# A change to a kernel

A Trainium2 kernel in raw Bass. Each change is traced through the code before it is run; then its result is given, and at the end why.

## The inputs

From the reference program:

~~~python
kernel_name = 'mk_xattn_seq_d4_seqx_r8_0faa02'
~~~

The reference program's inputs, by name, type and shape:

~~~text
x: float32 [8, 128, 256]
ctx_2048: float32 [8, 128, 256]
mask_BxS2_bf1: bool [8, 128]
mask_Bx1xSxS2_ff0: float32 [8, 1, 128, 128]
L0_xattn_w_q: float32 [256, 256]
L0_xattn_w_k: float32 [256, 256]
L0_xattn_w_v: float32 [256, 256]
L0_xattn_w_o: float32 [256, 256]
L0_xattn_alpha: float32 []
L1_xattn_ln1_w: float32 [256]
L1_xattn_ln1_b: float32 [256]
L1_xattn_q_w: float32 [256, 256]
L1_xattn_q_b: float32 [256]
L1_xattn_k_w: float32 [256, 256]
L1_xattn_k_b: float32 [256]
L1_xattn_v_w: float32 [256, 256]
L1_xattn_v_b: float32 [256]
L1_xattn_cproj_w: float32 [256, 256]
L1_xattn_cproj_b: float32 [256]
L1_xattn_ln2_w: float32 [256]
L1_xattn_ln2_b: float32 [256]
L1_xattn_fc_w: float32 [256, 1024]
L1_xattn_fc_b: float32 [1024]
L1_xattn_proj_w: float32 [1024, 256]
L1_xattn_proj_b: float32 [256]
L2_xattn_Wq: float32 [256, 256]
L2_xattn_bq: float32 [256]
L2_xattn_Wk: float32 [256, 64]
L2_xattn_bk: float32 [64]
L2_xattn_Wv: float32 [256, 64]
L2_xattn_bv: float32 [64]
L2_xattn_Wo: float32 [256, 256]
L2_xattn_bo: float32 [256]
L2_xattn_gamma: float32 [256]
L2_xattn_beta: float32 [256]
L3_xattn_ln1_scale: float32 [256]
L3_xattn_ln1_offset: float32 [256]
L3_xattn_wq1: float32 [256, 2048]
L3_xattn_bq1: float32 [2048]
L3_xattn_wk1: float32 [256, 2048]
L3_xattn_bk1: float32 [2048]
L3_xattn_wv1: float32 [256, 2048]
L3_xattn_bv1: float32 [2048]
L3_xattn_wo1: float32 [2048, 256]
L3_xattn_bo1: float32 [256]
L3_xattn_bias_k1: float32 [1, 1, 16, 128]
L3_xattn_bias_v1: float32 [1, 1, 16, 128]
L3_xattn_ln2_scale: float32 [256]
L3_xattn_ln2_offset: float32 [256]
L3_xattn_wq2: float32 [256, 2048]
L3_xattn_bq2: float32 [2048]
L3_xattn_wk2: float32 [256, 2048]
L3_xattn_bk2: float32 [2048]
L3_xattn_wv2: float32 [256, 2048]
L3_xattn_bv2: float32 [2048]
L3_xattn_wo2: float32 [2048, 256]
L3_xattn_bo2: float32 [256]
L3_xattn_bias_k2: float32 [1, 1, 16, 128]
L3_xattn_bias_v2: float32 [1, 1, 16, 128]
L3_xattn_ln_mlp_scale: float32 [256]
L3_xattn_ln_mlp_offset: float32 [256]
L3_xattn_w_fc1: float32 [256, 1024]
L3_xattn_b_fc1: float32 [1024]
L3_xattn_w_fc2: float32 [1024, 256]
L3_xattn_b_fc2: float32 [256]
~~~

## The kernel

This version passes the check below. Parts that the changes do not touch are left out, as marked.

~~~python
import concourse.bass as bass
from concourse import mybir
from contextlib import ExitStack
F32 = mybir.dt.float32
R32 = mybir.dt.float32r
U8 = mybir.dt.uint8
ALU = mybir.AluOpType
ACT = mybir.ActivationFunctionType
AX_X = mybir.AxisListType.X
P = 128
D = 256
KT = D // P
NB = 4
HALVES = 2
B = NB * HALVES
# ... lines 16 to 23 left out
HG3 = 2
T3 = P + 2
GROUPS3 = [(0, 3), (3, 6), (6, 8)]
# ... lines 27 to 35 left out
def place(stack):
    at, n = {}, 0
    for name, rows in stack:
        at[name] = n
# ... lines 40 to 52 left out
    return sum(f[1] for f in fills[:n])
def read_by(fills, n, engine):
    return sum(engine in f[1] for f in fills[:n])
def products(pe, out, left, right, begin, end):
    (lh, ll), (rh, rl) = left, right
    pe.matmul(out, lh, rh, start=begin, stop=False)
    pe.matmul(out, ll, rh, start=False, stop=False)
    return pe.matmul(out, lh, rl, start=False, stop=end)
def network(nc, a, out):
    ctx = ExitStack()
    with ctx:
        def sb(name, shape, dt=F32, where=ctx):
            return where.enter_context(nc.sbuf_tensor(name, shape, dt))
        banks = [ctx.enter_context(nc.psum_tensor(f"bank{i}", [P, 512], F32)) for i in range(8)]
        Sb, Tb, Ab, Ob = banks[0:2], banks[2:4], banks[4:6], banks[6:8]
# ... lines 68 to 85 left out
        def row(name):
# ... lines 87 to 89 left out
        def pair(t, *idx):
            return t[(slice(None), 0) + idx], t[(slice(None), 1) + idx]
# ... lines 92 to 121 left out
        sem = lambda n: ctx.enter_context(nc.semaphore(n))
# ... lines 123 to 134 left out
        with nc.Block() as block:
# ... lines 136 to 153 left out
            def _(act):
# ... lines 155 to 166 left out
                for i, name in enumerate(ROWS):
                    act.dma_start(rows[:, i, :], a[name][None, :].broadcast_to([P, D])).then_inc(rows_loaded, 16)
                act.dma_start(bv2[:, :], a["L2_xattn_bv"][None, :].broadcast_to([P, 64])).then_inc(rows_loaded, 16)
                act.dma_start(alpha[:, :], a["L0_xattn_alpha"][None, :].broadcast_to([P, 1])).then_inc(rows_loaded, 16)
                for n in range(3):
                    act.wait_ge(loaded[n], 16)
                    nc.scalar.activation(w0[n][:, 0], stage[n][:, :, :], ACT.Copy).then_inc(high0, 1)
                act.wait_ge(wo_turned, 1)
                nc.scalar.activation(w0[3][:, 0], Ab[0][:, :].rearrange("p (k n) -> p k n", k=KT), ACT.Copy).then_inc(wo_high, 1)
                for n, (full, dst) in enumerate(((Sb[0], m0w), (Sb[1], v0w))):
                    act.wait_ge(m_full, n + 1)
                    nc.scalar.activation(dst[:, 0], full[:, :].rearrange("p (k n) -> p k n", k=KT), ACT.Copy).then_inc(m_high, 1)
                for n in range(7):
# ... lines 180 to 185 left out
                    nc.scalar.activation((w1 + w2)[n][:, 0], stage1[n][:, :, :], ACT.Copy).then_inc(high1, 1)
                act.wait_ge(wv2_loaded, 16)
                nc.scalar.activation(w2v[:, 0], stage_v[:, :, :], ACT.Copy).then_inc(high1, 1)
                act.wait_ge(fc_loaded, 16)
                nc.scalar.activation(fcw[:, 0], stage_fc[:, :, :], ACT.Copy).then_inc(high1, 1)
                act.wait_ge(pj_loaded, 16)
                nc.scalar.activation(pjw[:, 0], stage_pj[:, :, :], ACT.Copy).then_inc(high1, 1)
# ... lines 193 to 206 left out
            def _(dve):
# ... lines 208 to 214 left out
                for n in range(3):
                    dve.wait_ge(high0, n + 1)
                    nc.vector.tensor_tensor(w0[n][:, 1], stage[n][:, :, :], w0[n][:, 0].bitcast(F32), ALU.subtract).then_inc(low0, 1)
                dve.wait_ge(wo_high, 1)
                nc.vector.tensor_tensor(w0[3][:, 1], Ab[0][:, :].rearrange("p (k n) -> p k n", k=KT),
                                        w0[3][:, 0].bitcast(F32), ALU.subtract).then_inc(wo_low, 1)
# ... lines 221 to 278 left out
        sem = lambda n: ctx.enter_context(nc.semaphore(n))
        S = {n: sem(n) for n in (
            "c_loaded", "x_loaded", "mask1_loaded", "mask2_loaded", "T_full", "A_full", "S_full", "O_full",
            "T_act", "T_dve", "A_act", "A_dve", "S_sub", "O_read", "P_ready", "pv_done",
            "km_high", "km_low", "norm_ready", "var_ready", "rstd_ready", "x_biased", "g_ready", "g_high",
            "g_low", "g_used", "masks_ready", "vstep", "x_out")}
# ... lines 285 to 309 left out
        def split_high(act, dst, n):
            for kt in range(KT):
                act.wait_ge(S["T_full"], n + kt + 1)
                nc.scalar.activation(dst[:, 0, kt, :], Tb[(n + kt) % 2][:, :], ACT.Copy).then_inc(S["T_act"], 1)
        def split_low(dve, dst, n):
            for kt in range(KT):
                dve.wait_ge(S["T_act"], n + kt + 1)
                nc.vector.tensor_tensor(dst[:, 1, kt, :], Tb[(n + kt) % 2][:, :], dst[:, 0, kt, :].bitcast(F32),
                                        ALU.subtract).then_inc(S["T_dve"], 1)
# ... lines 319 to 348 left out
        def A_low(dve, dst, n, bias=None):
            for mt in range(KT):
# ... lines 351 to 357 left out
                i.then_inc(S["A_dve"], 1)
        def attend_pe(pe, L):
            G = L["G"]
            def scores(i):
# ... lines 362 to 369 left out
                bank = Sb[n % 2][:, :].rearrange("p (h t) -> p h t", h=4)
# ... lines 371 to 385 left out
                    last = nc.tensor.transpose(Tb[n % 2][:, h * P:(h + 1) * P], E[:, (L["S"] + i) % EXPS, h, :], ident[:, :])
                last.then_inc(S["T_full"], 1)
            def values(i):
                hg, b = divmod(i, NB)
                o_n, w = L["O"] + hg, L["hd"] + 1
                pe.wait_ge(S["T_act"], L["T"] + i + 1)
                if b == 0:
                    pe.wait_ge(S["O_read"], o_n - 1)
                bank = Ob[o_n % 2][:, 0:NB * 4 * w].rearrange("p (b h d) -> p b h d", b=NB, h=4)
# ... lines 395 to 397 left out
                last.then_inc(S["pv_done"], 1)
# ... lines 399 to 414 left out
        def evict_probs(act, s, t):
            act.wait_ge(S["T_full"], t + 1)
            if s >= 2:
                act.wait_ge(S["pv_done"], s - 1)
            nc.scalar.activation(PT[:, s % 2], Tb[t % 2][:, :].rearrange("p (h t) -> p h t", h=4), ACT.Copy).then_inc(S["T_act"], 1)
        def soften(dve, s, t):
            bank = Sb[s % 2][:, :].rearrange("p (h t) -> p h t", h=4)
            dve.wait_ge(S["S_full"], s + 1)
            nc.vector.tensor_reduce(mx[:, s % EXPS], bank, AX_X, ALU.max).then_inc(S["vstep"], 1)
# ... lines 424 to 427 left out
            nc.vector.tensor_tensor(E[:, s % EXPS], bank, mx[:, s % EXPS, :, None].broadcast_to([P, 4, P]),
                                    ALU.subtract).then_inc(S["S_sub"], 1)
# ... lines 430 to 448 left out
        def attend_dve(dve, L):
            w = L["hd"] + 1
            def normalise(hg):
                o_n = L["O"] + hg
                dve.wait_ge(S["pv_done"], L["S"] + NB * (hg + 1))
                dve.wait_ge(S["O_read"], o_n)
                bank = Ob[o_n % 2][:, 0:NB * 4 * w].rearrange("p (b h d) -> p b h d", b=NB, h=4)
                nc.vector.reciprocal(r1[:, :, :], bank[:, :, :, w - 1]).then_inc(S["vstep"], 1)
# ... lines 457 to 461 left out
            dve.wait_ge(S["A_dve"], read_by(A_FILLS, L["kfill"] + KT, "V"))
# ... lines 463 to 472 left out
        def norm(dve, src, dst, nb, w):
# ... lines 474 to 481 left out
            for b in range(nb):
                nc.vector.scalar_tensor_tensor(out=dst[:, b], in0=src(b), scalar=mv[:, b, 0:1], in1=w,
                                               op0=ALU.subtract, op1=ALU.mult).then_inc(S["vstep"], 1)
# ... lines 485 to 487 left out
        def power(pool, n, nb, eps):
            pool.wait_ge(S["var_ready"], nb * n)
            nc.gpsimd.tensor_scalar(var[:, 0:nb], mv[:, 0:nb, 1], eps, 1.0, ALU.add, ALU.mult).then_inc(S["pool_step"], 1)
# ... lines 491 to 495 left out
        def mlp_pe(pe, fills, n, o_n):
# ... lines 497 to 503 left out
            def down(m):
# ... lines 505 to 508 left out
                for b in range(NB):
                    bank = Ob[(o_n + b // 2) % 2][:, (b % 2) * D:(b % 2 + 1) * D]
# ... lines 511 to 521 left out
        def mlp_act(act, fills, n, func, bias):
            for m in range(MT):
# ... lines 524 to 527 left out
                nc.scalar.activation(g[:, m % 2], Ab[(n + m) % 2][:, :], func, bias=col(bias, m)).then_inc(S["A_act"], 1)
                act.wait_ge(S["A_act"], read_by(fills, n + m + 1, "A"))
                nc.scalar.activation(gT[:, m % 2, 0], g[:, m % 2], ACT.Copy).then_inc(S["g_high"], 1)
        def mlp_dve(dve):
            for m in range(MT):
                dve.wait_ge(S["g_high"], m + 1)
                nc.vector.tensor_tensor(gT[:, m % 2, 1], g[:, m % 2], gT[:, m % 2, 0].bitcast(F32), ALU.subtract).then_inc(S["g_low"], 1)
        def mlp_add(dve, o_n):
            dve.wait_ge(S["g_used"], MT)
            for f in range(2):
                nc.vector.tensor_tensor(xh[:, 2 * f:2 * f + 2], Ob[(o_n + f) % 2][:, :].rearrange("p (b d) -> p b d", b=2),
                                        xh[:, 2 * f:2 * f + 2], ALU.add).then_inc(S["O_read"], 1)
        fT = {n: first(T_FILLS, n) for n in ("c", "x", "p0", "z1", "ctx1", "z2", "x2", "ctx2")}
        fA = {n: first(A_FILLS, n) for n in ("q0", "v0", "k1", "v1", "q1", "o1", "k2", "v2", "fc", "q2", "o2")}
        with nc.Fori(0, HALVES) as half:
            with nc.Block() as block:
                @block.sync
                def _(sp):
                    sp.dma_start(o[:, :, :], a["ctx_2048"][bass.ds(half * NB, NB)].rearrange("b t d -> t b d")).then_inc(S["c_loaded"], 16)
                    sp.dma_start(xh[:, :, :], a["x"][bass.ds(half * NB, NB)].rearrange("b t d -> t b d")).then_inc(S["x_loaded"], 16)
                    sp.dma_start(mask1b[:, :], a["mask_BxS2_bf1"][bass.ds(half * NB, NB)].rearrange("b t -> (b t)")[None, :]).then_inc(S["mask1_loaded"], 16)
                    sp.dma_start(mask2f[:, :, :], a["mask_Bx1xSxS2_ff0"][bass.ds(half * NB, NB)].rearrange("b o q t -> q (b o) t")).then_inc(S["mask2_loaded"], 16)
                @block.tensor
                def _(pe):
# ... lines 552 to 560 left out
                    pe.wait_ge(S["A_dve"], 2)
# ... lines 562 to 574 left out
                    pe.wait_ge(S["A_dve"], read_by(A_FILLS, fA["v0"] + 2, "V"))
                    for b in range(NB):
# ... lines 577 to 579 left out
                        last.then_inc(S["O_full" if b < NB - 1 else "pv_done"], 1)
# ... lines 581 to 586 left out
                    pe.wait_ge(S["A_dve"], read_by(A_FILLS, fA["q1"] + KT, "V"))
# ... lines 588 to 607 left out
                    pe.wait_ge(S["A_dve"], read_by(A_FILLS, fA["q2"] + KT, "V"))
# ... lines 609 to 644 left out
                def _(pool):
# ... lines 646 to 648 left out
                    nc.gpsimd.tensor_tensor(xh[:, :, :], xh[:, :, :], row("L1_xattn_cproj_b")[:, None, :].broadcast_to([P, NB, D]),
                                            ALU.add).then_inc(S["x_biased"], 1)
# ... lines 651 to 655 left out
                    nc.gpsimd.tensor_tensor(xh[:, :, :], xh[:, :, :], row("L1_xattn_proj_b")[:, None, :].broadcast_to([P, NB, D]),
                                            ALU.add).then_inc(S["x_biased"], 1)
# ... lines 658 to 662 left out
                    nc.gpsimd.tensor_tensor(xh[:, :, :], xh[:, :, :], row("L2_xattn_bo")[:, None, :].broadcast_to([P, NB, D]),
                                            ALU.add).then_inc(S["x_biased"], 1)
# ... lines 665 to 668 left out
                def _(dve):
                    steps[0] = norms[0] = 0
                    dve.wait_ge(S["mask1_loaded"], 16)
                    nc.vector.tensor_scalar(key_mask[0:1, :], mask1b[:, :], 1.0, BIG, ALU.subtract, ALU.mult).then_inc(S["masks_ready"], 1)
# ... lines 673 to 675 left out
                    nc.vector.tensor_tensor(mask2[:, 1], mask2f[:, :, :], mask2[:, 0].bitcast(F32), ALU.subtract).then_inc(S["masks_ready"], 1)
# ... lines 677 to 679 left out
                    for f in range(2):
                        n = fA["v0"] + f
                        dve.wait_ge(S["A_full"], n + 1)
                        nc.vector.tensor_copy(v0[:, 2 * f:2 * f + 2, 0:D], Ab[n % 2][:, :].rearrange("p (b d) -> p b d", b=2)).then_inc(S["A_dve"], 1)
                    soften(dve, 0, fT["p0"])
                    A_low(dve, kT, fA["k1"], "L1_xattn_k_b")
                    for f in range(2):
                        n = fA["v1"] + f
                        dve.wait_ge(S["A_full"], n + 1)
                        nc.vector.tensor_tensor(v1[:, 2 * f:2 * f + 2, :, 0:16], Ab[n % 2][:, :].rearrange("p (b h d) -> p b h d", b=2, d=16),
                                                row("L1_xattn_v_b").rearrange("p (h d) -> p h d", d=16)[:, None].broadcast_to([P, 2, 16, 16]),
                                                ALU.add).then_inc(S["A_dve"], 1)
                    for b in range(NB):
                        if b < NB - 1:
                            dve.wait_ge(S["O_full"], b + 1)
                        else:
                            dve.wait_ge(S["pv_done"], 1)
# ... lines 697 to 703 left out
                        nc.vector.scalar_tensor_tensor(out=xh[:, b], in0=Ob[b % 2][:, 0:D], scalar=r0[:, b:b + 1], in1=xh[:, b],
                                                       op0=ALU.mult, op1=ALU.add).then_inc(S["O_read"], 1)
                    dve.wait_ge(S["O_read"], NB)
                    norm(dve, lambda b: xh[:, b], z, NB, row("L1_xattn_ln1_w"))
                    for b in range(NB):
                        nc.vector.scalar_tensor_tensor(out=z[:, b], in0=z[:, b], scalar=rstd[:, b:b + 1], in1=row("L1_xattn_ln1_b"),
                                                       op0=ALU.mult, op1=ALU.add).then_inc(S["norm_ready"], 1)
# ... lines 711 to 715 left out
                    for f in range(2):
                        n = fA["o1"] + f
                        dve.wait_ge(S["A_full"], n + 1)
                        nc.vector.tensor_tensor(xh[:, 2 * f:2 * f + 2], Ab[n % 2][:, :].rearrange("p (b d) -> p b d", b=2),
                                                xh[:, 2 * f:2 * f + 2], ALU.add).then_inc(S["A_dve"], 1)
                    dve.wait_ge(S["A_dve"], read_by(A_FILLS, fA["o1"] + 2, "V"))
                    dve.wait_ge(S["T_full"], fT["z1"] + KT)
                    norm(dve, lambda b: xh[:, b], z, NB, row("L1_xattn_ln2_w"))
                    for b in range(NB):
                        nc.vector.scalar_tensor_tensor(out=z[:, b], in0=z[:, b], scalar=rstd[:, b:b + 1], in1=row("L1_xattn_ln2_b"),
                                                       op0=ALU.mult, op1=ALU.add).then_inc(S["norm_ready"], 1)
# ... lines 727 to 730 left out
                    nc.vector.tensor_tensor(v2[:, :, :, 0:8], Ab[n % 2][:, 0:NB * 64].rearrange("p (b h d) -> p b h d", b=NB, d=8),
                                            bv2[:, :].rearrange("p (h d) -> p h d", d=8)[:, None].broadcast_to([P, NB, 8, 8]),
                                            ALU.add).then_inc(S["A_dve"], 1)
# ... lines 734 to 742 left out
                    for f in range(2):
                        n = fA["o2"] + f
                        dve.wait_ge(S["A_full"], n + 1)
                        nc.vector.tensor_tensor(xh[:, 2 * f:2 * f + 2], Ab[n % 2][:, :].rearrange("p (b d) -> p b d", b=2),
                                                xh[:, 2 * f:2 * f + 2], ALU.add).then_inc(S["A_dve"], 1)
                    dve.wait_ge(S["A_dve"], read_by(A_FILLS, fA["o2"] + 2, "V"))
                    dve.wait_ge(S["T_full"], fT["z2"] + KT)
                    norm(dve, lambda b: xh[:, b], z, NB, row("L2_xattn_gamma"))
                    for b in range(NB):
                        nc.vector.scalar_tensor_tensor(out=x_all[:, bass.ds(half * NB + b, 1), :], in0=z[:, b:b + 1], scalar=rstd[:, b:b + 1],
                                                       in1=row("L2_xattn_beta")[:, None, :], op0=ALU.mult, op1=ALU.add).then_inc(S["x_out"], 1)
            for each in S.values():
                nc.sync.sem_clear(each)
            nc.all_engine_barrier()
        s3 = ExitStack()
        cT3 = sb("cT3", [P, 2, KT, B * P], R32, s3)
        hT3 = sb("hT3", [P, 2, KT, B * P], R32, s3)
        t3 = ExitStack()
        c3 = sb("c3", [P, B, D], F32, t3)
        z3 = sb("z3", [P, B, D], F32, t3)
        t3.close()
        wst = [sb(f"wst_{n}", [P, KT, HG3 * P], F32, s3) for n in "qkv"]
        wo_st = sb("wo_st", [P, HG3, D], F32, s3)
        w3 = [sb(f"w3_{n}", [P, 2, KT, HG3 * P], R32, s3) for n in "qkv"]
        wo3 = sb("wo3", [P, 2, HG3, D], R32, s3)
        v_row = sb("v_row", [P, HG3 * P], F32, s3)
        bias_v_row = sb("bias_v_row", [P, HG3 * P], F32, s3)
        qT3 = sb("qT3", [P, 2, 2, B * P], R32, s3)
        kT3 = sb("kT3", [P, 2, 2, B, T3], R32, s3)
        vf = sb("vf", [P, 2, 2, HG3 * P], F32, s3)
        v3 = sb("v3", [P, 2, B, HG3 * P], R32, s3)
        E3 = sb("E3", [P, EXPS, 3, T3], F32, s3)
        PT3 = sb("PT3", [P, 2, 2, 3 * P], R32, s3)
        ctxT3 = sb("ctxT3", [P, 2, HG3, B * P], R32, s3)
        mx3 = sb("mx3", [P, EXPS, 3], F32, s3)
        nm3 = sb("nm3", [P, EXPS, 3], F32, s3)
        sum3 = sb("sum3", [P, EXPS, 3], F32, s3)
# ... lines 780 to 798 stand in the diff
            if isinstance(p, int) and p == PAIRS:
                return FINISH
            if isinstance(p, int) and p == 0:
                return [w for w in PASS if w[1] != -1]
            if isinstance(p, int) and p == PAIRS - 1:
                return [w for w in PASS if w[1] != 1]
# ... lines 805 to 824 stand in the diff
            with eng.Fori(1, PAIRS - 1) as p:
                do(p)
            do(PAIRS - 1)
            do(PAIRS)
        def reached(eng, sem, value):
            if not isinstance(value, int) or value > 0:
                eng.wait_ge(sem, value)
        sem = lambda n: ctx.enter_context(nc.semaphore(f"{n}3"))
        N = {n: sem(n) for n in (
            "wq_loaded", "wk_loaded", "wv_loaded", "wo_loaded", "rows_loaded", "rowb_loaded", "w_high", "w_low", "wo_high", "wo_low",
            "v_row_ready", "A_full", "A_act", "A_dve", "bias_high", "bias_low", "v_high", "v_low",
            "S_full", "max_ready", "nm_ready", "exp_done", "r_ready", "P_ready", "T_full", "T_act", "T_dve", "pv_done",
            "ctx_high", "ctx_low", "act_apart", "pool_apart")}
        def attention3(att):
# ... lines 839 to 843 left out
            with nc.Block() as block:
                @block.sync
                def _(sp):
                    if att == 0:
                        sp.dma_start(c3[:, :, :], a["ctx_2048"].rearrange("b t d -> t b d")).then_inc(S["c_loaded"], 16)
                @block.tensor
                def _(pe):
                    for n, (what, f) in enumerate(turns):
                        if (what, f) == ("c", 0):
                            pe.wait_ge(S["c_loaded"], 16)
                        if (what, f) == ("h", 0):
                            pe.wait_ge(S["norm_ready"], B)
# ... lines 856 to 865 left out
                def _(act):
                    for n, (what, f) in enumerate(turns):
# ... lines 868 to 870 left out
                        nc.scalar.activation(dst[:, 0, kt, half * TOK:(half + 1) * TOK], Tb[n % 2][:, :], ACT.Copy).then_inc(S["T_act"], 1)
                @block.gpsimd
                def _(pool):
                    psteps[0] = 0
                    power(pool, 1, B, LN_EPS)
                    pool.wait_ge(S["norm_ready"], B)
                    nc.gpsimd.tensor_tensor(x_all[:, :, :], x_all[:, :, :], row(bo)[:, None, :].broadcast_to([P, B, D]), ALU.add)
                @block.vector
                def _(dve):
                    steps[0] = norms[0] = 0
                    norm(dve, lambda b: x_all[:, b], z3, B, row(ln_w))
                    for b in range(B):
                        nc.vector.scalar_tensor_tensor(out=z3[:, b], in0=z3[:, b], scalar=rstd[:, b:b + 1], in1=row(ln_b),
                                                       op0=ALU.mult, op1=ALU.add).then_inc(S["norm_ready"], 1)
                    for n, (what, f) in enumerate(turns):
                        kt, half = divmod(f, 2)
                        dst = cT3 if what == "c" else hT3
                        part = (kt, slice(half * TOK, (half + 1) * TOK))
                        dve.wait_ge(S["T_act"], n + 1)
                        nc.vector.tensor_tensor(dst[:, 1, part[0], part[1]], Tb[n % 2][:, :],
                                                dst[:, 0, part[0], part[1]].bitcast(F32), ALU.subtract).then_inc(S["T_dve"], 1)
            for n in ("c_loaded", "T_full", "T_act", "T_dve", "vstep", "var_ready", "rstd_ready", "norm_ready", "pool_step"):
                nc.sync.sem_clear(S[n])
            nc.all_engine_barrier()
            def const(kind, p, h):
                return cols[:, kind, bass.ds(p * HG3 + h, 1)]
            with nc.Block() as block:
                @block.sync
# ... lines 899 to 908 stand in the diff
                    def load_out(p):
                        reached(sp, N["wo_low"], p * 1)
                        sp.dma_start(wo_st[:, :, :], a[names["wo"]][bass.ds(p * HG3 * P, HG3 * P), :].rearrange("(h p) n -> p h n", p=P)
                                     ).then_inc(N["wo_loaded"], 16)
                    load_pair(0)
                    load_out(0)
                    load_pair(1)
                    with sp.Fori(1, PAIRS - 1) as p:
                        load_out(p)
                        load_pair(p + 1)
                    load_out(PAIRS - 1)
                @block.gpsimd
                def _(pool):
                    def do(p):
                        for step in steps_of(p):
                            what, dp, h, j = step
                            if what == "row":
                                pool.wait_ge(N["rows_loaded"], (p + 2) * 16)
                                pool.wait_ge(N["rowb_loaded"], (p + 2) * 16)
                                nc.gpsimd.tensor_tensor(v_row[:, :], v_row[:, :], bias_v_row[:, :], ALU.subtract).then_inc(N["v_row_ready"], 1)
                            elif what == "WO":
                                pool.wait_ge(N["wo_loaded"], (p + 1) * 16)
                                if not (isinstance(p, int) and p == 0):
                                    pool.wait_ge(N["A_full"], fill3(p, ("out", -1, 0, NB - 1))[1] + 1)
                                pool.sem_inc(N["pool_apart"], 1)
# ... lines 934 to 940 stand in the diff
                                e = E3[:, g_ % EXPS, 0:nb, 0:P]
                                nc.gpsimd.tensor_tensor(e, e, rs3[:, g_ % EXPS, 0:nb, None].broadcast_to([P, nb, P]),
                                                        ALU.mult).then_inc(N["P_ready"], 1)
                    passes(pool, do)
                @block.scalar
                def _(act):
                    def do(p):
# ... lines 948 to 957 stand in the diff
                                bank, n = fill3(p, step)
                                act.wait_ge(N["A_full"], n + 1)
                                reached(act, N["S_full"], (p + dp) * NG + (3 * h - 3))
                                act.sem_inc(N["act_apart"], 1)
                                c = const(0 if what == "q" else 1, p + dp, h)
                                if what == "q":
                                    nc.scalar.activation(qT3[:, h, 0, j * TOK:(j + 1) * TOK], Ab[bank][:, :], ACT.Identity,
                                                         bias=c).then_inc(N["A_act"], 1)
                                else:
                                    nc.scalar.activation(kT3[:, h, 0, j * NB:(j + 1) * NB, 0:P],
                                                         Ab[bank][:, :].rearrange("p (b t) -> p b t", b=NB), ACT.Identity,
# ... lines 969 to 976 stand in the diff
                                act.wait_ge(N["nm_ready"], p * NG + (g_ + 1))
                                reached(act, N["T_full"], p * NG + (g_ - EXPS + 1))
                                reached(act, N["r_ready"], p * NG + (g_ - EXPS + 1))
                                for b in range(GROUPS3[j][1] - GROUPS3[j][0]):
                                    last = nc.scalar.activation(E3[:, g_ % EXPS, b, 0:P + 1], Sb[g_ % 2][:, b * T3:b * T3 + P + 1], ACT.Exp,
                                                                scale=SCALE3, bias=nm3[:, g_ % EXPS, b:b + 1],
                                                                accum_out=sum3[:, g_ % EXPS, b:b + 1])
                                last.then_inc(N["exp_done"], 1)
                            elif what == "T":
                                g_ = 3 * h + j
                                w = (GROUPS3[j][1] - GROUPS3[j][0]) * P
                                act.wait_ge(N["T_full"], (p + dp) * NG + (g_ + 1))
                                reached(act, N["pv_done"], (p + dp) * NG + (g_ - 1))
                                nc.scalar.activation(PT3[:, g_ % 2, 0, 0:w], Tb[g_ % 2][:, 0:w], ACT.Copy).then_inc(N["T_act"], 1)
                            elif what == "PV" and j >= 1:
                                act.wait_ge(N["pv_done"], (p + dp) * NG + (3 * h + j + 1))
                                if (h, j) == (0, 1) and not (isinstance(p, int) and p == 0):
                                    act.wait_ge(N["A_full"], fill3(p, ("out", -1, 0, NB - 1))[1] + 1)
                                act.sem_inc(N["act_apart"], 1)
                                nc.scalar.activation(ctxT3[:, 0, h, (j - 1) * TOK:j * TOK], Ob[j - 1][:, :], ACT.Identity,
                                                     bias=const(3, p + dp, h)).then_inc(N["ctx_high"], 1)
                    passes(act, do)
                @block.vector
                def _(dve):
                    def do(p):
                        pending = []
                        def settle(keep=0):
                            while len(pending) > keep:
                                g_, nb = pending.pop(0)
                                dve.wait_ge(N["exp_done"], p * NG + (g_ + 1))
                                reached(dve, N["P_ready"], p * NG + (g_ - EXPS + 1))
# ... lines 1008 to 1017 stand in the diff
                                dve.wait_ge(N["A_act"], high3(p, step))
                                c = const(0 if what == "q" else 1, p + dp, h)
                                if what == "q":
                                    high, low, full = (qT3[:, h, 0, j * TOK:(j + 1) * TOK], qT3[:, h, 1, j * TOK:(j + 1) * TOK], Ab[bank][:, :])
                                else:
                                    high, low = kT3[:, h, 0, j * NB:(j + 1) * NB, 0:P], kT3[:, h, 1, j * NB:(j + 1) * NB, 0:P]
                                    full = Ab[bank][:, :].rearrange("p (b t) -> p b t", b=NB)
                                nc.vector.scalar_tensor_tensor(out=low, in0=full, scalar=c, in1=high.bitcast(F32), op0=ALU.add,
                                                               op1=ALU.subtract).then_inc(N["A_dve"], 1)
                                if what == "k" and j == 1:
                                    key = const(2, p + dp, h).broadcast_to([P, B])
                                    nc.vector.tensor_copy(kT3[:, h, 0, :, P], key).then_inc(N["bias_high"], 1)
                                    dve.wait_ge(N["bias_high"], (p + dp) * HG3 + (h + 1))
                                    nc.vector.tensor_tensor(kT3[:, h, 1, :, P], key, kT3[:, h, 0, :, P].bitcast(F32),
                                                            ALU.subtract).then_inc(N["bias_low"], 1)
                            elif what == "v":
# ... lines 1034 to 1047 stand in the diff
                                dve.wait_ge(N["S_full"], p * NG + (g_ + 1))
                                bank = Sb[g_ % 2][:, 0:nb * T3].rearrange("p (b t) -> p b t", b=nb)[:, :, 0:P + 1]
                                nc.vector.tensor_reduce(mx3[:, g_ % EXPS, 0:nb], bank, AX_X, ALU.max).then_inc(N["max_ready"], 1)
                                dve.wait_ge(N["max_ready"], p * NG + (g_ + 1))
# ... lines 1052 to 1058 stand in the diff
                                dve.wait_ge(N["T_act"], (p + dp) * NG + (g_ + 1))
                                nc.vector.tensor_tensor(PT3[:, g_ % 2, 1, 0:w], Tb[g_ % 2][:, 0:w], PT3[:, g_ % 2, 0, 0:w].bitcast(F32),
                                                        ALU.subtract).then_inc(N["T_dve"], 1)
                            elif what == "PV" and j >= 1:
                                dve.wait_ge(N["ctx_high"], (p + dp) * NC + (2 * h + j))
                                nc.vector.scalar_tensor_tensor(
                                    out=ctxT3[:, 1, h, (j - 1) * TOK:j * TOK], in0=Ob[j - 1][:, :], scalar=const(3, p + dp, h),
                                    in1=ctxT3[:, 0, h, (j - 1) * TOK:j * TOK].bitcast(F32), op0=ALU.add,
                                    op1=ALU.subtract).then_inc(N["ctx_low"], 1)
                            elif what == "out":
                                bank, n = fill3(p, step)
                                dve.wait_ge(N["A_full"], n + 1)
                                nc.vector.tensor_tensor(x_all[:, 2 * j:2 * j + 2], Ab[bank][:, :].rearrange("p (b d) -> p b d", b=2),
                                                        x_all[:, 2 * j:2 * j + 2], ALU.add).then_inc(N["A_dve"], 1)
                        settle()
                    passes(dve, do)
                @block.tensor
                def _(pe):
                    def do(p):
                        for step in steps_of(p):
                            what, dp, h, j = step
                            if what in ("q", "k", "v", "out"):
                                bank, n = fill3(p, step)
                                reached(pe, N["A_dve"], n - 1)
# ... lines 1083 to 1095 stand in the diff
                                        last = products(pe, Ab[bank][:, e * HG3 * P:(e + 1) * HG3 * P],
                                                        pair(cT3, kt, slice(b * P, (b + 1) * P)), pair(w3[2], kt), kt == 0, kt == KT - 1)
                                last.then_inc(N["A_full"], 1)
                            elif what == "S":
                                g_ = 3 * h + j
                                reached(pe, N["exp_done"], p * NG + (g_ - 1))
                                if j == 0:
# ... lines 1103 to 1109 stand in the diff
                                    last = products(pe, Sb[g_ % 2][:, e * T3:(e + 1) * T3],
                                                    (qT3[:, h, 0, b * P:(b + 1) * P], qT3[:, h, 1, b * P:(b + 1) * P]),
                                                    (kT3[:, h, 0, b], kT3[:, h, 1, b]), True, True)
                                last.then_inc(N["S_full"], 1)
                            elif what == "T":
                                g_ = 3 * h + j
                                reached(pe, N["T_dve"], (p + dp) * NG + (g_ - 1))
                                pe.wait_ge(N["P_ready"], (p + dp) * NG + (g_ + 1))
                                for e in range(GROUPS3[j][1] - GROUPS3[j][0]):
                                    last = nc.tensor.transpose(Tb[g_ % 2][:, e * P:(e + 1) * P], E3[:, g_ % EXPS, e, 0:P], ident[:, :])
                                last.then_inc(N["T_full"], 1)
# ... lines 1121 to 1128 stand in the diff
                                    e = b - GROUPS3[j][0]
                                    last = products(pe, Ob[b // NB][:, (b % NB) * P:(b % NB + 1) * P],
                                                    (v3[:, 0, b, h * P:(h + 1) * P], v3[:, 1, b, h * P:(h + 1) * P]),
                                                    (PT3[:, g_ % 2, 0, e * P:(e + 1) * P], PT3[:, g_ % 2, 1, e * P:(e + 1) * P]), True, True)
                                last.then_inc(N["pv_done"], 1)
                            elif what == "out":
                                if j == 0:
                                    pe.wait_ge(N["wo_low"], p * 1)
                                pe.wait_ge(N["ctx_low"], p * NC + (j // 2 - 1))
                                for e in range(2):
                                    b = 2 * j + e
                                    for hh in range(HG3):
                                        last = products(pe, Ab[bank][:, e * D:(e + 1) * D], pair(ctxT3, hh, slice(b * P, (b + 1) * P)),
                                                        pair(wo3, hh), hh == 0, hh == HG3 - 1)
# ... lines 1143 to 1148 left out
        with nc.Block() as block:
            @block.scalar
            def _(act):
                for i, name in enumerate(ROWS3):
                    act.dma_start(rows[:, i, :], a[name][None, :].broadcast_to([P, D])).then_inc(rows_in, 16)
# ... lines 1154 to 1164 left out
        sem = lambda n: ctx.enter_context(nc.semaphore(n))
        fc_in, pj_in, split3 = sem("fc_in"), sem("pj_in"), sem("split3")
        with nc.Block() as block:
            @block.sync
            def _(sp):
                sp.dma_start(fc_st[:, :, :], a["L3_xattn_w_fc1"].rearrange("(k p) n -> p k n", p=P)).then_inc(fc_in, 16)
                sp.dma_start(pj_st[:, :, :], a["L3_xattn_w_fc2"].rearrange("(m p) n -> p m n", p=P)).then_inc(pj_in, 16)
            @block.scalar
            def _(act):
                act.wait_ge(fc_in, 16)
                nc.scalar.activation(fcw[:, 0], fc_st[:, :, :], ACT.Copy).then_inc(split3, 1)
                act.wait_ge(pj_in, 16)
                nc.scalar.activation(pjw[:, 0], pj_st[:, :, :], ACT.Copy).then_inc(split3, 1)
# ... lines 1178 to 1185 left out
        with nc.Fori(0, HALVES) as half:
            with nc.Block() as block:
                @block.vector
                def _(dve):
# ... lines 1190 to 1193 left out
                    for b in range(NB):
                        nc.vector.scalar_tensor_tensor(out=z[:, b], in0=z[:, b], scalar=rstd[:, b:b + 1], in1=row("L3_xattn_ln_mlp_offset"),
                                                       op0=ALU.mult, op1=ALU.add).then_inc(S["norm_ready"], 1)
# ... lines 1197 to 1201 left out
                def _(pool):
# ... lines 1203 to 1205 left out
                    nc.gpsimd.tensor_tensor(xh[:, :, :], xh[:, :, :], row("L3_xattn_b_fc2")[:, None, :].broadcast_to([P, NB, D]),
                                            ALU.add).then_inc(S["x_biased"], 1)
# ... lines 1208 to 1219 left out
                def _(sp):
                    sp.wait_ge(S["O_read"], 2)
                    sp.dma_start(out[bass.ds(half * NB, NB)].rearrange("b t d -> t b d"), xh[:, :, :]).then_inc(S["stored"], 16)
                    sp.wait_ge(S["stored"], 16)
# ... lines 1224 to 1242 left out
~~~

## The check

Each version is built for the chip and then run in the instruction-level simulator with its race detector on. The run must end, and the outputs must be finite and agree with the reference within bounds. A version can fail by a data race, a semaphore race, a deadlock, NaN or inf, wrong values, a read of memory that it has not written, or a refusal by the build. The simulator fills memory that was never written with NaN and refuses most reads of bytes that still belong to an earlier tile. The race detector takes semaphore waits and drains, with what follows from them, as order. Queue order serves between TensorE's matmuls and transposes, except in the row-tile case below; on another engine it does not order a compute instruction's write after an earlier compute instruction's read, whatever the distance. It also counts as data races, when nothing orders them, two engines on one PSUM bank and 32-partition quadrant, reads included; two matmuls from different row tiles of one tiling mode into one bank and quadrant; and two Pool instructions in which different Q7 cores both read or both write the same 16 partitions, the cores being counted from each operand's start partition. A wait on an engine's compute instruction covers its earlier compute instructions. Most reads of SBUF or PSUM bytes last written under another tensor's name are refused, padding included.

## Change 1, to the kernel above

~~~diff
--- before.py
+++ after.py
@@ -780,19 +780,21 @@
         rs3 = sb("rs3", [P, EXPS, 3], F32, s3)
         s3.close()
         SCALE3 = float(P) ** -0.5
-        PASS = [("T", -1, 1, 2), ("PV", -1, 1, 1), ("S", 0, 0, 0), ("q", 0, 1, 0), ("S", 0, 0, 1), ("q", 0, 1, 1), ("PV", -1, 1, 2),
-                ("v", 0, 0, 0), ("v", 0, 0, 1), ("v", 0, 0, 2), ("v", 0, 0, 3), ("W", 1, 0, 0), ("T", 0, 0, 0), ("S", 0, 0, 2),
-                ("out", -1, 0, 0), ("out", -1, 0, 1), ("T", 0, 0, 1), ("PV", 0, 0, 0), ("out", -1, 0, 2), ("out", -1, 0, 3),
-                ("W", 1, 2, 0), ("T", 0, 0, 2), ("k", 0, 1, 0), ("WO", 0, 0, 0), ("PV", 0, 0, 1), ("k", 0, 1, 1), ("PV", 0, 0, 2), ("S", 0, 1, 0),
-                ("W", 1, 1, 0), ("S", 0, 1, 1), ("q", 1, 0, 0), ("q", 1, 0, 1), ("T", 0, 1, 0), ("S", 0, 1, 2), ("row", 1, 0, 0), ("k", 1, 0, 0),
-                ("T", 0, 1, 1), ("PV", 0, 1, 0), ("k", 1, 0, 1)]
-        HEAD_START = [("W", 1, 0, 0), ("W", 1, 2, 0), ("W", 1, 1, 0), ("row", 1, 0, 0)] + [w for w in PASS if w[1] == 1 and w[0] in "qk"]
+        PASS = [("S", 0, 0, 0), ("q", 0, 1, 0), ("P", 0, 0, 0), ("T", -1, 1, 2), ("q", 0, 1, 1), ("PV", -1, 1, 1), ("W", 1, 0, 0), ("v", 0, 0, 1),
+                ("S", 0, 0, 1), ("v", 0, 0, 2), ("P", 0, 0, 1), ("T", 0, 0, 0), ("k", 0, 1, 0), ("PV", -1, 1, 2), ("v", 0, 0, 3),
+                ("S", 0, 0, 2), ("k", 0, 1, 1), ("P", 0, 0, 2), ("T", 0, 0, 1), ("W", 1, 1, 0), ("out", -1, 0, 0), ("PV", 0, 0, 0), ("W", 1, 2, 0),
+                ("out", -1, 0, 1),
+                ("S", 0, 1, 0), ("out", -1, 0, 2), ("P", 0, 1, 0), ("T", 0, 0, 2), ("out", -1, 0, 3), ("row", 1, 0, 0), ("PV", 0, 0, 1), ("WO", 0, 0, 0),
+                ("S", 0, 1, 1), ("q", 1, 0, 0), ("P", 0, 1, 1), ("T", 0, 1, 0), ("q", 1, 0, 1), ("PV", 0, 0, 2), ("k", 1, 0, 0),
+                ("S", 0, 1, 2), ("k", 1, 0, 1), ("P", 0, 1, 2), ("T", 0, 1, 1), ("PV", 0, 1, 0), ("v", 1, 0, 0)]
+        HEAD_START = [("W", 1, n, 0) for n in range(3)] + [("row", 1, 0, 0)] + [w for w in PASS if w[1] == 1 and w[0] in "qkv"]
         FINISH = [w for w in PASS if w[1] == -1]
         PAIRS = H3 // HG3
         FILLS = [w for w in PASS if w[0] in ("q", "k", "v", "out")]
         A_READS = [w for w in FILLS if w[0] in ("q", "k")]
-        NF, NG, NC = len(FILLS), 3 * HG3, 2 * HG3
-        AHEAD = 4
+        NF, NG, NC, NV = len(FILLS), 3 * HG3, 2 * HG3, B // 2
+        AHEAD = sum(w[1] == 1 for w in FILLS)
+        OUTS = NF - sum(w[0] != "out" for w in FILLS)
         def steps_of(p):
             if isinstance(p, int) and p == -1:
                 return HEAD_START
@@ -805,20 +807,18 @@
             return PASS
         def fill3(p, step):
             if isinstance(p, int) and p == -1:
-                at = [w for w in HEAD_START if w[0] in "qk"].index(step)
-                return at % 2, at
+                return FILLS.index(step) % 2, [w for w in HEAD_START if w[0] in "qkv"].index(step)
             at = FILLS.index(step)
             if isinstance(p, int) and p == 0:
                 outs = sum(w[0] == "out" for w in FILLS[:at])
                 return at % 2, AHEAD + at - outs
             if isinstance(p, int) and p == PAIRS:
-                at = [w for w in FINISH if w[0] == "out"].index(step)
-                return at % 2, NF * PAIRS - AHEAD + at
-            return at % 2, p * NF + at
+                return at % 2, NF * PAIRS - OUTS + [w for w in FINISH if w[0] == "out"].index(step)
+            return at % 2, p * NF + (AHEAD - OUTS + at)
         def high3(p, step):
             if isinstance(p, int) and p == -1:
                 return [w for w in HEAD_START if w[0] in "qk"].index(step) + 1
-            return p * len(A_READS) + (AHEAD + A_READS.index(step) + 1)
+            return p * len(A_READS) + (sum(w[1] == 1 for w in A_READS) + A_READS.index(step) + 1)
         def passes(eng, do):
             do(-1)
             do(0)
@@ -899,10 +899,10 @@
                 def _(sp):
                     def load_pair(p):
                         at = bass.ds(p * HG3 * P, HG3 * P)
-                        for n, (w, t) in enumerate((("wq", wst[0]), ("wv", wst[2]), ("wk", wst[1]))):
+                        for n, (w, t) in enumerate((("wq", wst[0]), ("wk", wst[1]), ("wv", wst[2]))):
                             reached(sp, N["w_low"], p * 3 + (n - 2))
                             sp.dma_start(t[:, :, :], a[names[w]][:, at].rearrange("(k p) n -> p k n", p=P)).then_inc(N[w + "_loaded"], 16)
-                        reached(sp, N["v_low"], p * NB)
+                        reached(sp, N["v_low"], p * NV)
                         sp.dma_start(v_row[:, :], a[names["bv"]][at][None, :].broadcast_to([P, HG3 * P])).then_inc(N["rows_loaded"], 16)
                         sp.dma_start(bias_v_row[:, :], a[names["bias_v"]].rearrange("a b h k -> (a b h k)")[at][None, :]
                                      .broadcast_to([P, HG3 * P])).then_inc(N["rowb_loaded"], 16)
@@ -934,7 +934,11 @@
                                 nc.gpsimd.tensor_scalar(wo3[:, 0], wo_st[:, :, :], 1.0, 1.0, ALU.mult, ALU.mult).then_inc(N["wo_high"], 1)
                                 pool.wait_ge(N["wo_high"], p + 1)
                                 nc.gpsimd.tensor_tensor(wo3[:, 1], wo_st[:, :, :], wo3[:, 0].bitcast(F32), ALU.subtract).then_inc(N["wo_low"], 1)
-                            elif what == "S":
+                            elif what == "v":
+                                pool.wait_ge(N["v_high"], (p + dp) * NV + (j + 1))
+                                nc.gpsimd.tensor_tensor(v3[:, 1, 2 * j:2 * j + 2], vf[:, j % 2], v3[:, 0, 2 * j:2 * j + 2].bitcast(F32),
+                                                        ALU.subtract).then_inc(N["v_low"], 1)
+                            elif what == "P":
                                 g_ = 3 * h + j
                                 nb = GROUPS3[j][1] - GROUPS3[j][0]
                                 pool.wait_ge(N["r_ready"], p * NG + (g_ + 1))
@@ -948,10 +952,9 @@
                         for step in steps_of(p):
                             what, dp, h, j = step
                             if what == "W":
-                                rank = (0, 2, 1)[h]
                                 act.wait_ge(N[("wq", "wk", "wv")[h] + "_loaded"], (p + 2) * 16)
                                 if not (isinstance(p, int) and p == -1):
-                                    last = (("q", 0, 1, 1), ("k", 0, 1, 1), ("v", 0, 0, NB - 1))[h]
+                                    last = (("q", 0, 1, 1), ("k", 0, 1, 1), ("v", 0, 0, 3))[h]
                                     act.wait_ge(N["A_full"], fill3(p, last)[1] + 1)
                                 nc.scalar.activation(w3[h][:, 0], wst[h][:, :, :], ACT.Copy).then_inc(N["w_high"], 1)
                             elif what in ("q", "k"):
@@ -969,8 +972,8 @@
                                                          bias=c).then_inc(N["A_act"], 1)
                             elif what == "v":
                                 act.wait_ge(N["A_dve"], fill3(p, step)[1] + 1)
-                                if j == 0:
-                                    reached(act, N["pv_done"], p * NG)
+                                group = [2 * j + 1 in range(*g_) for g_ in GROUPS3].index(True)
+                                reached(act, N["pv_done"], (p + dp) * NG + (3 + group + 1 - NG))
                                 nc.scalar.activation(v3[:, 0, 2 * j:2 * j + 2], vf[:, j % 2], ACT.Copy).then_inc(N["v_high"], 1)
                             elif what == "S":
                                 g_ = 3 * h + j
@@ -1008,10 +1011,10 @@
                                 nc.vector.reciprocal(rs3[:, g_ % EXPS, 0:nb], sum3[:, g_ % EXPS, 0:nb]).then_inc(N["r_ready"], 1)
                         for step in steps_of(p):
                             what, dp, h, j = step
-                            if what not in ("q", "k", "S", "W"):
+                            if what == "P":
                                 settle()
-                            if what == "W":
-                                dve.wait_ge(N["w_high"], p * 3 + (3 + (0, 2, 1)[h] + 1))
+                            elif what == "W":
+                                dve.wait_ge(N["w_high"], p * 3 + (3 + h + 1))
                                 nc.vector.tensor_tensor(w3[h][:, 1], wst[h][:, :, :], w3[h][:, 0].bitcast(F32), ALU.subtract).then_inc(N["w_low"], 1)
                             elif what in ("q", "k"):
                                 bank, n = fill3(p, step)
@@ -1034,14 +1037,10 @@
                                 bank, n = fill3(p, step)
                                 dve.wait_ge(N["A_full"], n + 1)
                                 if j == 0:
-                                    dve.wait_ge(N["v_row_ready"], p + 1)
-                                reached(dve, N["v_high"], p * NB + (j - 1))
-                                reached(dve, N["v_low"], p * NB + (j - 1))
+                                    dve.wait_ge(N["v_row_ready"], p + (dp + 1))
+                                reached(dve, N["v_low"], (p + dp) * NV + (j - 1))
                                 nc.vector.tensor_tensor(vf[:, j % 2], Ab[bank][:, :].rearrange("p (b n) -> p b n", b=2),
                                                         v_row[:, None, :].broadcast_to([P, 2, HG3 * P]), ALU.add).then_inc(N["A_dve"], 1)
-                                dve.wait_ge(N["v_high"], p * NB + (j + 1))
-                                nc.vector.tensor_tensor(v3[:, 1, 2 * j:2 * j + 2], vf[:, j % 2], v3[:, 0, 2 * j:2 * j + 2].bitcast(F32),
-                                                        ALU.subtract).then_inc(N["v_low"], 1)
                             elif what == "S":
                                 g_ = 3 * h + j
                                 nb = GROUPS3[j][1] - GROUPS3[j][0]
@@ -1052,7 +1051,6 @@
                                 nc.vector.tensor_scalar(nm3[:, g_ % EXPS, 0:nb], mx3[:, g_ % EXPS, 0:nb], -SCALE3, None,
                                                         ALU.mult).then_inc(N["nm_ready"], 1)
                                 pending.append((g_, nb))
-                                settle(1)
                             elif what == "T":
                                 g_ = 3 * h + j
                                 w = (GROUPS3[j][1] - GROUPS3[j][0]) * P
@@ -1083,13 +1081,15 @@
                             if what in ("q", "k"):
                                 w = 0 if what == "q" else 1
                                 if dp == 1 and j == 0:
-                                    pe.wait_ge(N["w_low"], p * 3 + (3 + (1, 3)[w]))
+                                    pe.wait_ge(N["w_low"], p * 3 + (3 + w + 1))
                                 src = hT3 if what == "q" else cT3
                                 for kt in range(KT):
                                     last = products(pe, Ab[bank][:, :], pair(w3[w], kt, slice(h * P, (h + 1) * P)),
                                                     pair(src, kt, slice(j * TOK, (j + 1) * TOK)), kt == 0, kt == KT - 1)
                                 last.then_inc(N["A_full"], 1)
                             elif what == "v":
+                                if dp == 1 and j == 0:
+                                    pe.wait_ge(N["w_low"], p * 3 + (3 + 3))
                                 for e in range(2):
                                     b = 2 * j + e
                                     for kt in range(KT):
@@ -1103,7 +1103,9 @@
                                     if h == 1:
                                         pe.wait_ge(N["A_dve"], fill3(p, ("k", 0, 1, 1))[1] + 1)
                                     else:
-                                        pe.wait_ge(N["A_dve"], AHEAD if isinstance(p, int) and p == 0 else p * NF)
+                                        before = [w for w in PASS if w[1] == 1 and w[0] in "qkv"]
+                                        after_k = len(before) - before.index(("k", 1, 0, 1)) - 1
+                                        pe.wait_ge(N["A_dve"], (AHEAD if isinstance(p, int) and p == 0 else p * NF + (AHEAD - OUTS)) - after_k)
                                     pe.wait_ge(N["bias_low"], p * HG3 + (h + 1))
                                 for b in range(*GROUPS3[j]):
                                     e = b - GROUPS3[j][0]
@@ -1121,8 +1123,8 @@
                             elif what == "PV":
                                 g_ = 3 * h + j
                                 pe.wait_ge(N["T_dve"], (p + dp) * NG + (g_ + 1))
-                                if g_ == 0:
-                                    pe.wait_ge(N["v_low"], (p + 1) * NB)
+                                if h == 0:
+                                    pe.wait_ge(N["v_low"], (p + dp) * NV + (j + 2))
                                 if j < 2:
                                     reached(pe, N["ctx_low"], (p + dp) * NC + (2 * h + j - 1))
                                 for b in range(*GROUPS3[j]):
~~~

### Trace

1. The diff, hunk by hunk.
 - `PASS` is reordered: "P" steps are new, "v" j=0 moves to the previous pass (dp=1), and `HEAD_START` is q, k, v with W in order 0, 1, 2. `NV` = 4, and `AHEAD` and `OUTS` are now computed.
 - `fill3` and `high3`: new numbering of the Ab fills and of A_act.
 - sync: loads in order wq, wk, wv; the row waits on `v_low` count in NV.
 - gpsimd: the low half of v moves here; the probability multiply moves from "S" to "P".
 - scalar: the W waits, and a `pv_done` wait at every "v".
 - vector: `settle()` runs only at "P"; the `w_high` count, `v_row_ready` and `v_low` waits change; the v subtraction is removed.
 - tensor: the `w_low` counts, the A_dve wait of S h=0, and the `v_low` wait of PV change.

2. Fill numbers. FILLS in order: q010, q011, v1, v2, k010, v3, k011, out0..out3, q100, q101, k100, k101, v100. So NF=16, AHEAD=5, OUTS=4.
 - Pass -1: indices 11..15 give banks 1,0,1,0,1 and n = 0..4.
 - Pass 0: indices 0..6 give n = 5..11, banks 0,1,0,1,0,1,0. q100 is then n = 5+11-4 = 12 in bank 1, and v100 is n = 16.
 - Pass 1 starts at 16+1 = 17 in bank 0. Pass PAIRS-1 ends at 16·PAIRS-5 in bank 0 (out3, index 10). The finish starts at 16·PAIRS-4 in bank 1.
 Does `reached(pe, N["A_dve"], n - 1)` still protect each bank? Banks alternate strictly and n has no gap, so yes. For q and k the ACT read precedes the A_dve increment through A_act.

3. A_act. There are eight A_READS, four with dp=1. Pass -1 counts 1..4, pass 0 starts at 5, and pass 1 at 8+5 = 13 after pass 0's last, 12. Consistent.

4. Weights. W0, W1, W2 stand at steps 6, 19, 22 of PASS, so `w_low` for Wn in pass p is 3p+3+n+1. PE waits 3p+4 for q, 3p+5 for k and 3p+6 for v (`3 + 3`). Pass -1 gives 1, 2, 3. Is a weight overwritten while in use? W0 waits for q011 (step 4), W1 for k011 (step 16), W2 for v3 (step 14), all on A_full, and the next readers (q100, k100, v100) come later. Staging: load_pair(p) waits 3p+n-2, which is exactly the `w_low` of Wn for pair p-1, emitted in pass p-2. For p=1 that is 1, 2, 3, all from the head start.

5. v_row. Pair k uses v j=0 in pass k-1 and j=1..3 in pass k. load_pair(p) waits `v_low` 4p, so every read for pair p-1 is over, because the chain DVE, A_dve, ACT, v_high, Pool leads to `v_low`. In pass 0 the row step (29) waits 32 on rows_loaded; load_pair(1)'s row DMA starts after v3 at step 14. The sync queue also has load_out(1) waiting for WO of pass 0 (step 31), needed only in pass 1. No cycle. DVE waits `p + (dp + 1)`: 1 in the head start, 2 in pass 0, matching the row count.

6. vf, two slots. DVE writes slot j%2 for pair k after `v_low` 4k+j-1. For j=0 that is 4k-1, when v2 of pair k-1 is low; for j=1, 4k, when v3 is; for j=2, 4k+1. The dropped `v_high` wait: could DVE overwrite vf while ACT reads? Pool's subtraction waits `v_high` before raising `v_low`, so the ACT read is covered.

7. Pool's new subtraction. Operands are vf in fp32, the v3 high half viewed as fp32, and v3 low in float32r, all in SBUF, each [128, 2, 256]. The Trainium skill bars GPSIMD from PSUM, and the WO branch already produces a float32r output on this engine. It waits `v_high` (p+dp)·4+j+1, and ACT raises that in j order. All writes are full-partition, with each core on its own rows.

8. v3 overwritten early? ACT waits `pv_done` 6k + (3+group+1-6). For j=0 group 0: 6k-2, i.e. PV h=1 j=0 of pair k-1. For j=1 and 2 group 1: 6k-1. For j=3 group 2: 6k. Each names the last reader of batch 2j+1, and batch 2j lies in the same or an earlier group. In step order PV010 is 43 and v100 is 44; PV -1 1 1 is 5 and v1, v2 are 7, 9; PV -1 1 2 is 13 and v3 is 14. Pool's low half follows v_high. Reading side: PV h=0 waits `v_low` 4k+j+2. Group 0 (batches 0-2) needs v0 and v1: 2. Group 1 (3-5) needs three, group 2 four. Head 1 follows on the same queue.

9. Scores. S000 waits A_dve AHEAD - after_k; the filtered list is q,q,k,k,v, so after_k is 1. Pass 0 waits 4, and k101 is n=3. Pass 1 waits 17-1 = 16, and pass 0's k101 is n=15. Pass p is 16p against n = 16p-1. `bias_low` 2p+1 is unchanged. Head 1's k011 (16) precedes S010 (24). Overwriting kT3 and qT3: h=0 waits S_full 6k-3, h=1 waits 6k, both already issued.

10. Softmax rings. Each S is followed by its P before the next S, so `pending` never holds more than one entry. `settle()` waits exp_done before the reciprocal, and no second S is needed for progress: ACT needs only nm_ready, emitted in the S step. EXPS is not printed; even at two, S002 (15) needs T000 (11), S010 (24) needs T001 (18), S011 (32) needs T002 (27), S012 (39) needs T010 (35), and S001 (8) needs the old T012 (3). nm3 and mx3 reuse is covered, since DVE waited exp_done of every earlier group. T waits P_ready, whose steps precede: P012 at 41 serves T at step 3 of the next pass.

11. T stands before PV -1 1 1. Is PT3 overwritten? T g=5 writes slot 1 after `pv_done` g-1, which is four PVs, through PV010 (43); g=4 uses slot 0. T000 (11) needs PV g=4 (5), T001 (18) needs PV g=5 (13), T002 (27) needs PV000 (21), T010 (35) needs PV001 (30), T011 (42) needs PV002 (37). All earlier. Ob: PV j=0 waits ctx_low 4k+2h-1, j=1 waits 4k+2h, whose readers stand earlier; one bank is never read and written together.

12. Outputs. out0 (20) waits ctx_low 4p-1 and out2 waits 4p; the PVs at 5 and 13 supply them. The first new ctxT3 write, PV001 at 30, waits A_full of out3 (28), and WO at 31 waits the same. Both use the renumbered `fill3`. In the finish only T, two PVs and four outs remain, and they keep that order.

13. Deadlock by step order: every wait examined names the same step's producer or an earlier step, and all engines walk one list. `reached` drops nonpositive integer values in passes -1 and 0. Buffers keep their sizes, so space does not move. Lines left out (EXPS, the final clears of N) are not judged.

14. Weighing. No fault is met. The riskiest new access is v100 written into v3 one pass ahead, while head 1 of the current pair still reads v3; `reached(act, N["pv_done"], (p + dp) * NG + (3 + group + 1 - NG))` closes it. The forecast is a pass, with some doubt left for the lines not printed.

Verdict before the run: it passes the check (chance of passing: 84 in 100).

### Result

The version passed the check.

## Why change 1 passed

A near version deadlocked:

~~~text
DeadlockException: Deadlock detected!
simulate(): machine quiescent with 8 timeline(s) still parked — deadlock:
  Core 0: PE waits for DVE, DVE waits for PE.
  The program has branches, so an instruction said to be still to come may never run.
  Core 0: PE is stuck at I-8274 (FusedRegOps, just before kernel.py:58): A_dve3 (Sem174) is 18 and must be >= 20. DVE I-3763 (TensorScalarPtr, kernel.py:1031) would add 1, but comes 4 instructions after I-3755, where DVE is stuck; 77 more instructions would add to it.
[cut]
~~~

From that version to this one (the hunks that bear on the fault; 11 others are left out):

~~~diff
--- before.py
+++ after.py
@@ -1107,5 +1104,7 @@
                                         pe.wait_ge(N["A_dve"], fill3(p, ("k", 0, 1, 1))[1] + 1)
                                     else:
-                                        pe.wait_ge(N["A_dve"], p * NF + (fill3(-1, ("k", 1, 0, 1))[1] + 1))
+                                        before = [w for w in PASS if w[1] == 1 and w[0] in "qkv"]
+                                        after_k = len(before) - before.index(("k", 1, 0, 1)) - 1
+                                        pe.wait_ge(N["A_dve"], (AHEAD if isinstance(p, int) and p == 0 else p * NF + (AHEAD - OUTS)) - after_k)
                                     pe.wait_ge(N["bias_low"], p * HG3 + (h + 1))
                                 for b in range(*GROUPS3[j]):
~~~

The easiest break is the renumbered Ab fill count, above all PE's wait before `("S", 0, 0, 0)`. The rule comes from the code: in this step list a wait must not ask for an increment of a later step if the engine that raises it first waits for something that the waiter issues at or behind that wait.

Here FILLS holds 16 entries, AHEAD is 5, OUTS is 4. Pass 0 omits the four outs, so 5 + 12 = 17 fills exist when pass 1 starts. The wait `p * NF + (AHEAD - OUTS)) - after_k` asks 16 + 1 - 1 = 16; pass 0's last k fill is n = 15, whose increment makes 16. Pass 0 itself asks 5 - 1 = 4.

The near version asked `p * NF + (fill3(-1, ("k", 1, 0, 1))[1] + 1)`, and its AHEAD is not printed; 6, with NF 16 and OUTS 4 as here, fits the message. For p = 1 that is 16 + 4 = 20, but 6 + 12 = 18 fills exist before S000, if it is the first step there as it is here. The message reads exactly so: `A_dve3` "is 18 and must be >= 20". DVE likely sits on S000's `S_full`, and its next A_dve increment comes only after that.

The old expression ignored the four absent outs. Putting it beside the new PASS would still ask 20 of 17 (not run). `fill3` and `high3` stay consistent: pass 1 starts at fill 17, bank 0.

On a chip. No chip run of this version is shown, and a pass in the simulator leaves that open.

The trace in hindsight. Step 9 decided it: it recounts the A_dve wait as 4, then 16, against n = 3 and n = 15. Step 2's numbering supports it. Step 13 overstates with "all engines walk one list": the sync queue runs `load_pair` and `load_out` in its own order and never calls `steps_of`; step 5 had traced its row and output loads, so nothing turns on it. Step 1 is too narrow with "`settle()` runs only at "P"": the printed `settle()` after the step loop remains, though it finds nothing pending. Step 10's "ACT needs only nm_ready" leaves out the `T_full` and `r_ready` waits before the exponential; it then checks the T steps, and the P steps that raise `r_ready` stand earlier too. The other recounted numbers agree, including the `pv_done` values 6k-2, 6k-1, 6k-1, 6k. Step 10 rested on the unprinted EXPS and argued for two; the pass settles that doubt, and those about left-out lines, for the simulator only.

To carry over. When a software-pipelined step list is reordered and its first and last passes omit steps, recompute every cumulative wait from the number of increments that really precede it, not from passes times list length plus a head-start index.
